# Reordered attention pipeline: new step order, weighted sums issued in two halves per cycle, and maximum subtraction split over two row groups of the PE array

A Trainium2 kernel in Tile, reviewed for correctness before it was run.

## The reference

~~~python
import numpy as np
import jax
import jax.numpy as jnp
def _softmax(x, axis=-1):
    return jax.nn.softmax(x, axis=axis)
def _gelu(x):
    return jax.nn.gelu(x, approximate=True)
def _silu(x):
    return jax.nn.silu(x)
def _sigmoid(x):
    return jax.nn.sigmoid(x)
def _layernorm(x, axis=-1, eps=1e-05):
    m = jnp.mean(x, axis=axis, keepdims=True)
    v = jnp.var(x, axis=axis, keepdims=True)
    return (x - m) / jnp.sqrt(v + eps)
def _scatter_add(tgt, idx, src, axis=0):
    return tgt.at[idx].add(src)
def _segment_sum(src, seg, n):
    return jax.ops.segment_sum(src, seg, n)
kernel_name = 'mk_prb_d1_jaxref_r8_bee50d'
def setup_inputs(seed: int=0):
    np.random.seed(seed)
    _w = jnp.asarray
    def _L0_attn_setup():
        import jax, jax.numpy as jnp
        import numpy as np
        import math
        D = 128
        H = 16
        DH = D // H
        def sinusoidal_pe(length, d):
            pos = jnp.arange(length, dtype=jnp.float32)[:, None]
            div = jnp.exp(jnp.arange(0, d, 2, dtype=jnp.float32) * (-math.log(10000.0) / d))
            ang = pos * div
            return jnp.stack([jnp.sin(ang), jnp.cos(ang)], axis=-1).reshape(length, d)
        def _relative_shift(pos_score):
            B, Hh, S1, S2 = pos_score.shape
            padded = jnp.concatenate([jnp.zeros((B, Hh, S1, 1), pos_score.dtype), pos_score], axis=-1)
            padded = padded.reshape(B, Hh, S2 + 1, S1)
            return padded[:, :, 1:].reshape(B, Hh, S1, S2)
        key = jax.random.key(seed)
        ks = jax.random.split(key, 12)
        s = 0.02
        x = jax.random.normal(ks[0], (2, 256, D), dtype=jnp.float32)
        return {'x': x, 'ln_g': jnp.ones((D,), jnp.float32), 'ln_b': jnp.zeros((D,), jnp.float32), 'Wq': jax.random.normal(ks[1], (D, D), jnp.float32) * s, 'bq': jnp.zeros((D,), jnp.float32), 'Wk': jax.random.normal(ks[2], (D, D), jnp.float32) * s, 'bk': jnp.zeros((D,), jnp.float32), 'Wv': jax.random.normal(ks[3], (D, D), jnp.float32) * s, 'bv': jnp.zeros((D,), jnp.float32), 'Wp': jax.random.normal(ks[4], (D, D), jnp.float32) * s, 'Wo': jax.random.normal(ks[5], (D, D), jnp.float32) * s, 'bo': jnp.zeros((D,), jnp.float32), 'u_bias': jax.random.normal(ks[6], (H, DH), jnp.float32) * 0.05, 'v_bias': jax.random.normal(ks[7], (H, DH), jnp.float32) * 0.05}
    _L0_attn_in = _L0_attn_setup()
    def _L0_ffn_setup():
        import jax, jax.numpy as jnp
        import numpy as np
        import math
        D_IN = 128
        FEATURES = (512, 512, 128)
        BATCH, SEQ = (8, 256)
        def _conn_dense(kernel_bool, x):
            w = jnp.where(kernel_bool, jnp.float32(1.0), jnp.float32(-1.0))
            return x @ w
        key = jax.random.key(seed)
        kx, kk0, kk1, kk2 = jax.random.split(key, 4)
        x = jax.random.normal(kx, (BATCH, SEQ, D_IN), dtype=jnp.float32)
        k0 = jax.random.randint(kk0, (2 * D_IN, FEATURES[0]), 0, 2).astype(jnp.bool_)
        k1 = jax.random.randint(kk1, (FEATURES[0], FEATURES[1]), 0, 2).astype(jnp.bool_)
        k2 = jax.random.randint(kk2, (FEATURES[1], FEATURES[2]), 0, 2).astype(jnp.bool_)
        s0 = jnp.asarray(1.0 / math.sqrt(2 * D_IN), dtype=jnp.float32)
        s1 = jnp.asarray(1.0 / math.sqrt(FEATURES[0]), dtype=jnp.float32)
        s2 = jnp.asarray(1.0 / math.sqrt(FEATURES[1]), dtype=jnp.float32)
        return {'x': x, 'k0': k0, 'k1': k1, 'k2': k2, 's0': s0, 's1': s1, 's2': s2}
    _L0_ffn_in = _L0_ffn_setup()
    _d = {'L0_attn_x': _L0_attn_in['x'], 'L0_attn_ln_g': _L0_attn_in['ln_g'], 'L0_attn_ln_b': _L0_attn_in['ln_b'], 'L0_attn_Wq': _L0_attn_in['Wq'], 'L0_attn_bq': _L0_attn_in['bq'], 'L0_attn_Wk': _L0_attn_in['Wk'], 'L0_attn_bk': _L0_attn_in['bk'], 'L0_attn_Wv': _L0_attn_in['Wv'], 'L0_attn_bv': _L0_attn_in['bv'], 'L0_attn_Wp': _L0_attn_in['Wp'], 'L0_attn_Wo': _L0_attn_in['Wo'], 'L0_attn_bo': _L0_attn_in['bo'], 'L0_attn_u_bias': _L0_attn_in['u_bias'], 'L0_attn_v_bias': _L0_attn_in['v_bias'], 'L0_ffn_k0': _L0_ffn_in['k0'], 'L0_ffn_k1': _L0_ffn_in['k1'], 'L0_ffn_k2': _L0_ffn_in['k2'], 'L0_ffn_s0': _L0_ffn_in['s0'], 'L0_ffn_s1': _L0_ffn_in['s1'], 'L0_ffn_s2': _L0_ffn_in['s2']}
    _x0 = _d['L0_attn_x']
    _d['L0_attn_x'] = jax.random.normal(jax.random.fold_in(jax.random.key(seed), 1), (16, 512, 128), dtype=_x0.dtype)
    del _x0
    return _d
def reference(L0_attn_x, L0_attn_ln_g, L0_attn_ln_b, L0_attn_Wq, L0_attn_bq, L0_attn_Wk, L0_attn_bk, L0_attn_Wv, L0_attn_bv, L0_attn_Wp, L0_attn_Wo, L0_attn_bo, L0_attn_u_bias, L0_attn_v_bias, L0_ffn_k0, L0_ffn_k1, L0_ffn_k2, L0_ffn_s0, L0_ffn_s1, L0_ffn_s2):
    def _L0_attn_ref(x, ln_g, ln_b, Wq, bq, Wk, bk, Wv, bv, Wp, Wo, bo, u_bias, v_bias):
        import jax, jax.numpy as jnp
        import numpy as np
        import math
        D = 128
        H = 16
        DH = D // H
        def sinusoidal_pe(length, d):
            pos = jnp.arange(length, dtype=jnp.float32)[:, None]
            div = jnp.exp(jnp.arange(0, d, 2, dtype=jnp.float32) * (-math.log(10000.0) / d))
            ang = pos * div
            return jnp.stack([jnp.sin(ang), jnp.cos(ang)], axis=-1).reshape(length, d)
        def _relative_shift(pos_score):
            B, Hh, S1, S2 = pos_score.shape
            padded = jnp.concatenate([jnp.zeros((B, Hh, S1, 1), pos_score.dtype), pos_score], axis=-1)
            padded = padded.reshape(B, Hh, S2 + 1, S1)
            return padded[:, :, 1:].reshape(B, Hh, S1, S2)
        B, S, Dm = x.shape
        dh = Dm // H
        scale = dh ** (-0.5)
        pe = sinusoidal_pe(S, Dm)
        mu = jnp.mean(x, axis=-1, keepdims=True)
        var = jnp.var(x, axis=-1, keepdims=True)
        xn = (x - mu) / jnp.sqrt(var + 1e-05) * ln_g + ln_b
        q = (xn @ Wq + bq).reshape(B, S, H, dh)
        k = (xn @ Wk + bk).reshape(B, S, H, dh)
        v = (xn @ Wv + bv).reshape(B, S, H, dh)
        p = (pe @ Wp).reshape(S, H, dh)
        content = jnp.einsum('bihd,bjhd->bhij', q + u_bias, k)
        pos = jnp.einsum('bihd,jhd->bhij', q + v_bias, p)
        pos = _relative_shift(pos)
        attn = jax.nn.softmax((content + pos) * scale, axis=-1)
        head = jnp.einsum('bhij,bjhd->bihd', attn, v).reshape(B, S, Dm)
        return head @ Wo + bo
    def _L0_ffn_ref(x, k0, k1, k2, s0, s1, s2):
        import jax, jax.numpy as jnp
        import numpy as np
        import math
        D_IN = 128
        FEATURES = (512, 512, 128)
        BATCH, SEQ = (8, 256)
        def _conn_dense(kernel_bool, x):
            w = jnp.where(kernel_bool, jnp.float32(1.0), jnp.float32(-1.0))
            return x @ w
        h = jnp.concatenate([x, -x], axis=-1)
        h = s0 * _conn_dense(k0, h)
        h = jax.nn.relu(h) * 2
        h = s1 * _conn_dense(k1, h)
        h = jax.nn.relu(h) * 2
        h = s2 * _conn_dense(k2, h)
        return h
    x = L0_attn_x
    xn = _layernorm(x, axis=-1)
    x = x + _L0_attn_ref(xn, L0_attn_ln_g, L0_attn_ln_b, L0_attn_Wq, L0_attn_bq, L0_attn_Wk, L0_attn_bk, L0_attn_Wv, L0_attn_bv, L0_attn_Wp, L0_attn_Wo, L0_attn_bo, L0_attn_u_bias, L0_attn_v_bias) + _L0_ffn_ref(xn, L0_ffn_k0, L0_ffn_k1, L0_ffn_k2, L0_ffn_s0, L0_ffn_s1, L0_ffn_s2)
    return x
_drawn_inputs = setup_inputs
def setup_inputs(seed=0):
    import zlib
    import numpy as np
    out = dict(_drawn_inputs(seed))
    spreads = {'L0_attn_ln_g': (1.0, 0.6),
     'L0_attn_ln_b': (0.0, 0.8),
     'L0_attn_bq': (0.0, 0.8),
     'L0_attn_bk': (0.0, 2.0),
     'L0_attn_bv': (0.0, 0.8),
     'L0_attn_bo': (0.0, 0.333)}
    factors = {'L0_attn_Wq': 8.0,
     'L0_attn_Wk': 8.0,
     'L0_attn_Wv': 8.0,
     'L0_attn_Wp': 8.0,
     'L0_attn_Wo': 5.584,
     'L0_attn_u_bias': 8.0,
     'L0_attn_v_bias': 8.0}
    for name, (base, spread) in spreads.items():
        noise = np.random.default_rng([zlib.crc32(name.encode()), seed]).standard_normal(out[name].shape)
        drawn = base * np.exp(spread * noise) if base else spread * noise
        out[name] = jnp.asarray(drawn.astype(out[name].dtype))
    for name, factor in factors.items():
        out[name] = (out[name] * factor).astype(out[name].dtype)
    return out
~~~

## The kernel before

This version passed the check below.

Parts that the change does not touch are left out, as marked.

~~~python
import math
from contextlib import ExitStack, nullcontext
import concourse.bass as bass
import concourse.tile as tile
from concourse import mybir
from concourse.masks import make_identity
from concourse._compat import with_exitstack
F32 = mybir.dt.float32
F32R = mybir.dt.float32r
F16 = mybir.dt.float16
BF16 = mybir.dt.bfloat16
U8 = mybir.dt.uint8
I32 = mybir.dt.int32
AF = mybir.ActivationFunctionType
ALU = mybir.AluOpType
AX = mybir.AxisListType
B, S, D, H, DH = 16, 512, 128, 16, 8
P = 128
NC = S // P
DF = 512
NF = DF // P
VW = DH + 1
EPS = 1e-5
ORDERED = {mybir.EngineType.PE, mybir.EngineType.DVE, mybir.EngineType.Activation}
NU = P // 4
UL = 8
NL = NU // UL
UP = NU // 2
NQ = S // 4
LO_OFF, UP_OFF = S - 4, P - 4
WIN = LO_OFF + P
WIND = UP_OFF + P
PAD = P + 1
STEPS = "N0- A0 B0 G1- H1- X0- F0 Y0- T1- N1- V G0 X1- A1 Y1- H0 T0 B1 F1"
L0, L1 = 96, 96 + DH
_OTHERS = ((slice(0, L0), slice(0, L0)), (slice(L1, P), slice(L0, P - DH)))
EARLY = 9
ORDER = (*_OTHERS, (slice(L0, L1), slice(P - DH, P)))
LN_MAX = 11.5
X_MUL, W0_MUL, W1_MUL = 2.0 ** 11, 2.0 ** -4, 2.0 ** -9
def next_place(places, shape):
    tile, at = places
    n = math.prod(shape)
    places[1] += n
    dims = " ".join(f"d{i}" for i in range(len(shape)))
    sizes = {f"d{i}": m for i, m in enumerate(shape)}
    return tile[:, at : at + n].rearrange(f"p ({dims}) -> p {dims}", **sizes)
def attention_order():
    cycles = UP // 2
    last = H * NU // 2
    for c in range(last + 1 + cycles):
        for step in STEPS.split():
            if step == "V":
                if c > cycles:
                    yield "V", *divmod(c - 1 - cycles, cycles)
                elif c < cycles:
                    yield "W", c
                continue
            late = step.endswith("-")
            if late <= c < last + late:
                yield step[0], 2 * (c - late) + int(step[1])
@with_exitstack
def rel_attention_and_binary_ffn(
    ctx: ExitStack,
    tc: tile.TileContext,
    x,
    ln_g,
    ln_b,
    Wq,
    bq,
    Wk,
    bk,
    Wv,
    bv,
    Wp,
    Wo,
    bo,
    u_bias,
    v_bias,
    k0,
    k1,
    k2,
    s0,
    s1,
    s2,
    peT,
    out,
):
    nc = tc.nc
    scale = DH ** -0.5
    const = ctx.enter_context(tc.tile_pool(name="const", bufs=1))
    dram = ctx.enter_context(tc.tile_pool(name="dram", bufs=1, space=bass.MemoryType.DRAM))
    def cst(name, shape, dt=F32):
        return const.tile(shape, dt, tag=name, name=name)
    def scr(name, shape, dt):
        return dram.tile(shape, dt, tag=name, name=name)
    qu_scr = scr("qu_scr", [4, DH * H, B // 2, 2, S, 2], F16)
    qv_scr = scr("qv_scr", [4, DH * H, 5, NL, NC, UL, B], F16)
    k_scr = scr("k_scr", [4, DH * H, B, S], F16)
    p_scr = scr("p_scr", [4, DH * H, 2, WIN + 4], F16)
    pd_scr = scr("pd_scr", [4, DH * H, 2, 2, WIND + 1], F16)
    v_scr = scr("v_scr", [P, B, H, NC * VW], F32)
    sum_scr = scr("sum_scr", [H, DH, B, 2 * P], F32)
    rden_scr = scr("rden_scr", [H, B, 2 * P], F32)
    early_scr = scr("early_scr", [EARLY * DH, B, 2 * P], F32)
    res_scr = scr("res_scr", [B, S, D], F32)
    Q_PARTS, P_PARTS, K_PARTS = ((0, 3), (1, 2)), ((0, 2), (1, 3)), ((0, 2), (1, 3))
    ident = cst("ident", [P, P])
    ident_b = cst("ident_b", [P, P], BF16)
    sel = cst("sel", [P, P])
    wo_sb = cst("wo_sb", [P, D])
    e_scale = cst("e_scale", [P, 1])
    f_c = cst("f_c", [P, 1])
    k_flat = [cst(f"k_{n}", [P, 4 * S + 2], F16) for n in range(2)]
    k_t = [t[:, : 4 * S].rearrange("p (g j) -> p g j", g=4) for t in k_flat]
    win = [cst(f"win_{n}", [P, 2, WIN], F16) for n in range(2)]
# ... lines 117 to 122 left out
    early = ctx.enter_context(tc.tile_pool(name="early", bufs=1))
    wk = ctx.enter_context(tc.tile_pool(name="wk", bufs=2))
    psa = ctx.enter_context(tc.tile_pool(name="psa", bufs=1, space=bass.MemoryType.PSUM))
    e_t = [None, early.tile([P, B, NC, NC, 64], F32, tag="e_1", name="e_1")]
    a_t = psa.tile([P, 2, 2 * P], F32, tag="a", name="a_t")
    a_flat = a_t.rearrange("p g i -> p (g i)")
    sums = [early.tile([P, B, 2 * P], F32, tag="sums", name="sums")]
    spare = sums[0].rearrange("p b (n i) -> p (b n i)", n=2).rearrange("p (n i) -> p n i", i=S)
    places = [e_t[1].bitcast(F16).rearrange("p b c a i -> p (b c a i)"), 0]
    def load_head(h, m):
        src = p_scr.rearrange("t (d h) s j -> (t d) h s j", h=H)[:, h]
        src_d = pd_scr.rearrange("t (d h) s n j -> (t d) h s n j", h=H)[:, h]
        def load(n):
            rows_n = slice(32 * n, 32 * n + 32)
            nc.sync.dma_start(
                k_t[m][rows_n], k_scr.rearrange("t (d h) b j -> (t d) h b j", h=H)[:, h, n::4, :]
# ... lines 139 to 145 left out
    def load_queries(h, l):
# ... lines 147 to 149 left out
        def load(n):
            rows_n = slice(32 * n, 32 * n + 32)
            nc.sync.dma_start(
                qc_t[m][rows_n, :, n // 2].rearrange("p g i m -> p g (i m)"),
# ... lines 154 to 164 left out
    with ExitStack() as pre:
        setup = pre.enter_context(tc.tile_pool(name="setup", bufs=1))
        work = pre.enter_context(tc.tile_pool(name="work", bufs=2))
        psp = pre.enter_context(tc.tile_pool(name="psp", bufs=1, space=bass.MemoryType.PSUM))
        q_banks = psp.tile([P, 2, S], F32, tag="q", name="q_banks")
        p_banks = [psp.tile([P, S], F32, tag=f"p_{n}", name=f"p_{n}") for n in range(5)]
        F_BANKS = (2, 3, 4)
        turns = {}
        def psw(name, banks=(0, 1)):
            turns[banks] = turns.get(banks, 0) + 1
            return p_banks[banks[turns[banks] % len(banks)]]
        def sts(name, shape, dt=F32):
            return setup.tile(shape, dt, tag=name, name=name)
# ... lines 178 to 184 left out
        XB = 6
        RB = 3
        SPAN = 13.4
        def load_x(b):
            xn_all[b] = work.tile([P, NC, D], F32, tag="xn", name=f"xn_{b}", bufs=XB)
# ... lines 190 to 225 left out
        make_identity(nc, ident)
        nc.gpsimd.tensor_copy(ident_b, ident)
        nc.gpsimd.tensor_copy(
            sel.rearrange("p (r w) -> p r w", w=32),
            ident.rearrange("p (r w) -> p r w", w=32)[:, :, DH : DH + 1].to_broadcast([P, 4, 32]),
        )
        st1 = sts("st1", [P, B, NC, 2])
        once = cst("once", [P, B, NC])
        def norm(b):
            xn = xn_all[b]
            for c in range(NC):
                bn = work.tile([P, 6], F32, tag="bn", name=f"bn_{b}_{c}", bufs=4)
# ... lines 238 to 240 left out
            v, r, t = (
                work.tile([P, 2, NC], F32, tag=name, name=f"{name}_{b}")
                for name in ("var", "root", "step")
            )
            nc.vector.tensor_scalar(v[:, 0], var, EPS, None, ALU.add)
# ... lines 246 to 274 left out
        for t in range(NF):
            nc.scalar.activation(
                w1_sb[:, t, :], k1_r[:, t, :], AF.Identity, bias=w_mul[:, 2:3], scale=w_mul[:, 1:2]
            )
        def last_weights():
# ... lines 280 to 282 left out
            nc.vector.tensor_scalar(f_c, f_c, 4.0 / (X_MUL * W0_MUL * W1_MUL), None, ALU.mult)
            nc.scalar.activation(w2_sb, k2_r, AF.Copy, bias=-1.0, scale=2.0)
        wq_d, wk_d, wp_d = (sts(name, [P, D]) for name in ("wq_d", "wk_d", "wp_d"))
        rows_d = sts("rows_d", [4, 2, P])
# ... lines 287 to 292 left out
        def vectors():
# ... lines 294 to 300 left out
            for n in range(2):
                nc.tensor.transpose(pt[:, 4 * n : 4 * n + 4], rows_d[:, n], ident[:4, :4])
            nc.tensor.transpose(pt[:, 8:10], gb, ident[:2, :2])
            with tc.issue_after(first_split[0].ins):
                nc.vector.tensor_copy(cols, pt[:, :10])
# ... lines 306 to 325 left out
        def powers():
            pb = psw("bounds")
            w = w_abs.rearrange("p n d -> p (n d)")
            nc.tensor.matmul(pb[:, : 2 * D], lhsT=ab[:, 0], rhs=w[:, : 2 * D], start=True, stop=False)
            nc.tensor.matmul(
                pb[:, : 2 * D],
                lhsT=ab[:4, 1],
                rhs=rows_abs.rearrange("p n d -> p (n d)"),
                start=False,
                stop=True,
            )
            nc.tensor.matmul(
                pb[:, 2 * D : 3 * D], lhsT=ab[:, 1], rhs=w[:, 2 * D :], start=True, stop=True
            )
            nc.vector.tensor_reduce(bmax[:, 0:1], pb[:, :D], AX.X, ALU.max)
# ... lines 341 to 347 left out
            for t, mul in ((wp_d, k_mul), (wq_d, q_mul), (wk_d, k_mul)):
                nc.vector.tensor_scalar(t, t, mul, None, ALU.mult)
            nc.vector.tensor_tensor(e_scale, bmax[:, 0:1], bmax[:, 1:2], ALU.mult)
            nc.vector.tensor_scalar(e_scale, e_scale, 2.0 ** -26 * scale, None, ALU.mult)
            for n in range(2):
                nc.vector.tensor_scalar(
# ... lines 354 to 356 left out
        def positions():
            pp = psw("pp")
            nc.tensor.matmul(pp, lhsT=wp_d, rhs=pe_sb, start=True, stop=True)
            hi, lo = [t[:, PAD : PAD + S] for t in p_half]
            nc.scalar.copy(hi, pp)
# ... lines 362 to 392 left out
        def halves_to(src, n, hi, lo):
            nc.scalar.activation(hi, src, AF.Identity, bias=b_cols[:, n : n + 1])
            for r in range(4) if len(src.shape) == 4 else [slice(None)]:
                nc.vector.scalar_tensor_tensor(
                    lo[:, r], src[:, r], b_cols[:, n : n + 1], hi[:, r], ALU.add, ALU.subtract
                )
        def transposed2(b):
            pt = psw(f"pt2_{b}")
            for c in range(NC):
                nc.tensor.transpose(pt[:, c * P : (c + 1) * P], xn_all[b][:, c, :], ident)
            acts[b, 0] = [parts(b, 0)]
            split(pt, *acts[b, 0][0], relu=False)
            flipped[b] = pt
            if b + XB < B:
# ... lines 407 to 409 left out
        def with_bias(b):
            x2T[b] = x2T_places[b % 4]
            nc.scalar.activation(x2T[b], flipped.pop(b), AF.Identity, bias=b_c, scale=g_c)
        def project_q(b):
            for n in range(2):
                nc.tensor.matmul(
                    q_banks[:, n],
                    lhsT=wq_d,
                    rhs=x2T[b + n].rearrange("p (a l m) -> p l a m", a=NC, l=NL),
                    start=True,
                    stop=True,
                )
            halves_to(q_banks, 0, *qu_b)
# ... lines 423 to 430 left out
        def project_k(b):
            pk = psw(f"pk_{b}")
            nc.tensor.matmul(pk, lhsT=wk_d, rhs=x2T[b], start=True, stop=True)
            hv = [work.tile([P, S], F16, tag=f"hv{m}", name=f"hv{m}_{b}", bufs=3) for m in range(2)]
            halves_to(pk, 2, *hv)
# ... lines 436 to 438 left out
        def project_v(b):
            pv = psw(f"pv_{b}")
            for c in range(NC):
                nc.tensor.matmul(
                    pv[:, c * D : (c + 1) * D],
                    lhsT=x2T[b][:, c * P : (c + 1) * P],
                    rhs=wv_sb,
                    start=True,
                    stop=True,
                )
            vb = v_b[b % 2]
# ... lines 450 to 471 left out
        LAST = B - 1
        last_parts = {n: [[next_place(places, [S]) for _ in range(2)] for _ in range(NF)] for n in (1, 2)}
        last_res = next_place(places, [2 * S]).bitcast(F32)
        def split(src, hi, lo, relu):
# ... lines 476 to 478 left out
            else:
                nc.scalar.activation(hi, src, AF.Copy, scale=X_MUL)
                nc.vector.scalar_tensor_tensor(lo, src, X_MUL, hi, ALU.mult, ALU.subtract)
        def parts(b, layer, f=0):
            if b == LAST and layer > 0:
                return last_parts[layer][f]
            if layer == 0 and b % 6 < 2:
                both = spare[:, b % 6].bitcast(F16).rearrange("p (m i) -> p m i", m=2)
                return [both[:, m] for m in range(2)]
            return [
                work.tile([P, S], F16, tag=f"h{layer}{m}", name=f"h{layer}{m}_{b}_{f}", bufs=(4, 5, 4)[layer])
                for m in "hl"
            ]
        def ffn_products(b, layer, f, ph, ms=range(2)):
# ... lines 493 to 495 left out
            for m in ms:
                for t in range(n):
                    nc.tensor.matmul(
                        ph,
                        lhsT=w[:, t, f * P : (f + 1) * P],
                        rhs=h[t][m],
                        start=(m == 0 and t == 0),
                        stop=(m == 1 and t == n - 1),
                    )
        def ffn_split(b, layer, f, ph):
            part = parts(b, layer + 1, f)
            last = split(ph, *part, relu=True)
            if (b, layer, f) == (0, 0, NF - 1):
                first_split.append(last)
# ... lines 510 to 514 left out
        def ffn_residual(b):
# ... lines 516 to 518 left out
            last = nc.gpsimd.tensor_tensor(
                rows_of, rows_of, bo_sb.unsqueeze(1).to_broadcast([P, NC, D]), ALU.add
            )
            if 2 <= b < 10:
# ... lines 523 to 525 left out
            acts[b, 3] = res
        def ffn_last(b, cs=range(NC)):
            h = acts[b, 2]
            before = None
            for c in cs:
                with tc.issue_after(before.ins) if before else nullcontext():
                    for m in range(2):
                        for t in range(NF):
                            before = nc.tensor.matmul(
                                a_flat[:, c * D : (c + 1) * D],
                                lhsT=h[t][m][:, c * P : (c + 1) * P],
                                rhs=w2_sb[:, t, :],
                                start=(m == 0 and t == 0),
                                stop=(m == 1 and t == NF - 1),
                            )
        def ffn_out(b):
# ... lines 542 to 544 left out
            for c in range(NC):
                cs = slice(c * D, (c + 1) * D)
                nc.vector.scalar_tensor_tensor(
                    res[:, cs], a_flat[:, cs], by_row[:, c : c + 1], res[:, cs], ALU.mult, ALU.add
                )
            nc.sync.dma_start(
                res_scr[b].rearrange("(c p) d -> p c d", p=P), res.rearrange("p (c d) -> p c d", c=NC)
            )
        def biases():
            pt = psw("pt_bias")
            nc.tensor.matmul(
                pt[:, :D], lhsT=bv_col.to_broadcast([P, P]), rhs=wo_sb, start=True, stop=True
            )
            nc.vector.tensor_tensor(bo_sb, pt[:, :D], bo_sb, ALU.add)
# ... lines 559 to 565 left out
        for f in range(1, NF):
            for m in range(2):
                beside.append(lambda f=f, m=m: ffn_products(LAST, 1, f, a_flat, [m]))
            beside.append(lambda f=f: split_beside(f))
        for cs in ((0, 1), (2, 3)):
            beside.append(lambda cs=cs: ffn_last(LAST, cs))
        beside.append(lambda: ffn_out(LAST))
        queue = [
# ... lines 574 to 595 left out
        queue.append(next_quads)
        rate, turn = len(queue) / (SPAN * 5), 0.0
        stores = [[lambda: quads_stored(0)], load_head(0, 0), load_queries(0, 0)]
        stores += [[lambda: quads_stored(1)], load_queries(0, 1)]
        def more():
            nonlocal turn
            turn += rate
            if not queue:
                for do in stores.pop(0) if stores else ():
                    do()
            while turn >= 1 and queue:
                queue.pop(0)()
                turn -= 1
        transposed2(0)
        for f in range(NF):
            ffn_layer(0, 0, f)
            if f == 0:
                queue.pop(0)()
        last_weights()
        for b in range(LAST):
            for f in range(NF):
                ffn_layer(b, 1, f)
                more()
            for f in range(NF):
                ffn_layer(b + 1, 0, f)
            more()
            for n in ((0, 1), (2, 3))[b] if b < 2 else (b + 2,):
                if n < B:
# ... lines 624 to 628 left out
    big = big_end.enter_context(tc.tile_pool(name="big", bufs=1))
    with ExitStack() as att:
        ps = att.enter_context(tc.tile_pool(name="ps", bufs=1, space=bass.MemoryType.PSUM))
        s_t = [
            [ps.tile([P, 2, NC, 4, B], F32, tag=f"s_{n}_{m}", name=f"s_{n}_{m}") for m in range(2)]
            for n in range(3)
        ]
        t_t = ps.tile([P, 4, 2, P], BF16, tag="t", name="t_t")
        t_bank = t_t.rearrange("p n f i -> p (n f i)").bitcast(F32).rearrange("p (g i) -> p g i", g=2)
        manual = ExitStack()
        manual.enter_context(tc.manual_schedule(engines=ORDERED))
        def scores(n, half, st):
            side_m, u = st["m"], st["u"]
            sp = st["ps"][half]
            blocks = sp.rearrange("p c a r b -> p (c a) r b")
            kt = k_t[side_m]
            m = (u // UL) % 2
            qc = qc_t[m].rearrange("p g n (a i) m -> p g n a i m", a=NC)
            qp, qd = qp_t[m], qd_t[m]
            ul = u % UL
            for c in (2 * half, 2 * half + 1):
                for g in range(4):
                    nc.tensor.matmul(
                        sp[:, c % 2, :, :, 4 * g : 4 * g + 4].rearrange("p a r (n m) -> p n (a r) m", m=2),
                        lhsT=kt[:, g, c * P : (c + 1) * P],
                        rhs=qc[:, g, :, :, 4 * ul : 4 * ul + 4].rearrange("p n a r m -> p n a (r m)"),
                        start=(c % 2 == 0 and g == 0),
                        stop=False,
                        skip_group_check=True,
                    )
            for side, off, dist in ((0, LO_OFF, range(-1, -NC, -1)), (1, UP_OFF, range(1, NC))):
                for d in dist:
                    cs = [c for c in (2 * half, 2 * half + 1) if 0 <= c - d < NC]
                    if not cs:
                        continue
                    x0 = (cs[0] % 2) * NC + cs[0] - d
                    y0 = off + d * P - 4 * u
                    nc.tensor.matmul(
                        blocks[:, x0 : x0 + (NC + 1) * (len(cs) - 1) + 1 : NC + 1],
                        lhsT=win[side_m][:, side, y0 : y0 + P],
                        rhs=qp[:, side, :, cs[0] - d : cs[-1] - d + 1, ul, :].rearrange(
                            "p r a b -> p a r b"
                        ),
                        start=False,
                        stop=False,
                        skip_group_check=True,
                    )
            for t in range(2):
                x0 = 2 * half
                nc.tensor.matmul(
                    blocks[:, x0 : x0 + NC + 2 : NC + 1, 2 * t : 2 * t + 2],
                    lhsT=win_d[side_m][:, t, UP_OFF - 4 * u : WIND - 4 * u],
                    rhs=qd[:, t, :, 2 * half : 2 * half + 2, ul, :].rearrange("p r a b -> p a r b"),
                    start=False,
                    stop=False,
                    skip_group_check=True,
                )
        def flat(t):
            return t.rearrange("p c a r b -> p c (a r b)")
        def max_first(n, st):
            st["max"] = wk.tile([P, 2 * P], BF16, tag="m", name=f"m_{n}", bufs=3)
            nc.vector.tensor_reduce(
                st["max"], flat(st["ps"][0]).rearrange("p c x -> p x c"), AX.X, ALU.max
            )
        def max_second(n, st, c):
            nc.vector.tensor_tensor(st["max"], flat(st["ps"][1])[:, c], st["max"], ALU.max)
        def transposed(n, st):
            st["pt"] = t_t[:, 0]
            for f in range(2):
                nc.tensor.transpose(st["pt"][:, f, :], st["max"][:, f * P : (f + 1) * P], ident_b)
        def max_over_rows(n, st):
            st["nm"] = wk.tile([P, 2], BF16, tag="nm", name=f"nm_{n}")
            nc.vector.tensor_reduce(st["nm"], st["pt"], AX.X, ALU.max, negate=True)
        def exponentials(n, st, half):
            for f in range(2):
                nc.tensor.matmul(
                    flat(st["ps"][half])[:, :, f * P : (f + 1) * P],
                    lhsT=st["nm"][:, f : f + 1].to_broadcast([P, P]),
                    rhs=ident_b.unsqueeze(1).to_broadcast([P, 2, P]),
                    start=False,
                    stop=(f == 1),
                    skip_group_check=True,
                )
            i0 = 4 * (st["u"] % UP)
            cs = slice(2 * half, 2 * half + 2)
            nc.scalar.activation(
                st["eT"][:, :, cs, :, i0 : i0 + 4].rearrange("p b c a r -> p (c a) b r"),
                st["ps"][half].rearrange("p c a r b -> p (c a) b r"),
                AF.Exp,
                scale=e_scale,
            )
        def weighted(pair, k):
            half, g, c = k // (2 * NC), k // NC % 2, k % NC
            if g == 0 and c == 0:
                pair[half] = wk.tile([P, 2, 2 * P], F32, tag="av", name=f"av_{pair['n']}_{half}")
            at_end = pair["n"] == 2 * H - 1
            bank = free_bank if at_end and g else a_t
            for r in range(4):
                b = 8 * half + 2 * r + g
                v0 = (b * NC + c) * VW
                nc.tensor.matmul(
                    bank[32 * r : 32 * r + VW, g],
                    lhsT=v_t[pair["m"]][:, v0 : v0 + VW],
                    rhs=pair["eT"][:, b, c],
                    start=(c == 0),
                    stop=(c == NC - 1),
                    skip_group_check=True,
                )
            if c == NC - 1:
                nc.scalar.copy(pair[half][:, g], bank[:, g])
        free_bank = s_t[2][0].rearrange("p c a r b -> p c (a r b)")
        all_sums = sums[0]
        def rows_of_head(h):
            f0 = L0 if h == H - 1 else h * DH if h * DH < L0 else (h + 1) * DH
            return slice(f0, f0 + DH)
        def last_sums(pair, half, g):
            av = pair[half][:, g]
            dens = t_bank[:, 1]
            nc.tensor.matmul(dens, lhsT=sel, rhs=av, start=True, stop=True)
            inv = wk.tile([P, 2 * P], F32, tag="o", name=f"inv_{pair['n']}_{half}_{g}")
            nc.vector.reciprocal(inv, dens)
            nc.vector.tensor_tensor(av, av, inv, ALU.mult)
        def moved(pair, half, gs, engines):
            for r in range(4):
                b = 8 * half + 2 * r
                engines[r % len(engines)].dma_start(
                    all_sums[rows_of_head(pair["h"]), b + gs[0] : b + gs[-1] + 1],
                    pair[half][32 * r : 32 * r + DH, gs[0] : gs[-1] + 1],
                )
        def side_queue(n):
            return nc.gpsimd if n < 2 * H - 3 else nc.sync
        def stored_sums(pair, half):
            h, up, n = pair["h"], pair["up"], pair["n"]
            av, queue = pair[half], side_queue(n)
            den = wk.tile([P, S // 32], F32, tag="den", name=f"den_{n}_{half}", bufs=4)
            queue.dma_start(den, av[DH::32].rearrange("p g i -> p (g i)"))
            for r in range(4):
                b = 8 * half + 2 * r
                queue.dma_start(sum_scr[h, :, b : b + 2, :], av[32 * r : 32 * r + DH])
            bs = slice(8 * half, 8 * half + 8)
            def inverted():
                nc.vector.reciprocal(den, den)
                return inverse_stored() if n == 2 * H - 2 else inverse_stored
            def inverse_stored():
                queue.dma_start(rden_scr[h, bs].rearrange("b (q m) -> (b q) m", q=16), den)
                if half == 1:
                    return lambda: divided(pair, B)
                if n == 2 * H - 2:
                    return lambda: divided(pair, B // 2)
            return inverted
        def divided(pair, nb):
            h, up, queue = pair["h"], pair["up"], side_queue(pair["n"])
            raw, rden = (
                wk.tile([P, 2 * P], F32, tag=name, name=f"{name}_{pair['n']}", bufs=1)[: DH * nb]
                for name in ("raw", "rden")
            )
            queue.dma_start(raw, sum_scr[h, :, :nb])
            queue.dma_start(rden, rden_scr[h, :nb].unsqueeze(0).to_broadcast([DH, nb, 2 * P]))
            nc.gpsimd.tensor_tensor(raw, raw, rden, ALU.mult)
            if up and h < EARLY:
                dst = early_scr[h * DH : (h + 1) * DH]
            else:
# ... lines 791 to 793 left out
            return stored
        def half_rows(a, up, m, bs=slice(0, B)):
            return a[bs].rearrange("b (k m u i) d -> m u i (b k) d", k=2, m=2, u=2)[m, up]
        def res_rows(t, up, b, store=None):
            for m in range(2):
                rows_m = t[64 * m : 64 * m + 64].rearrange("p (k d) -> p k d", d=D)
                if store is None:
                    nc.sync.dma_start(rows_m, half_rows(res_scr, up, m, slice(b, b + 1)))
                else:
                    nc.sync.dma_start(half_rows(out, up, m, slice(b, b + 1)), rows_m)
        first_res = {}
        def load_first(b):
            if b < B:
                first_res[b] = wk.tile([P, 2 * P], F32, tag="o", name=f"o_{b}")
                res_rows(first_res[b], 0, b)
        def products(dst, b):
            for x in range(2):
                nc.tensor.matmul(
                    dst[:, x * D : (x + 1) * D],
                    lhsT=all_sums[:, b, x * P : (x + 1) * P],
                    rhs=wo_sb,
                    start=True,
                    stop=True,
                )
        def first_output(b, free):
            products(a_t[:, free], b)
            def added():
                t = first_res.pop(b)
                nc.vector.tensor_tensor(t, a_t[:, free], t, ALU.add)
                res_rows(t, 0, b, store=True)
                load_first(b + 2)
            return added
# ... lines 826 to 829 left out
        def load_last():
            for bs in (slice(0, B // 2), slice(B // 2, B)):
                for m in range(2):
                    nc.sync.dma_start(
                        last_res[64 * m : 64 * m + 64, bs].rearrange("p b (k d) -> p (b k) d", d=D),
                        half_rows(res_scr, 1, m, bs),
                    )
        def last_output(b0, step):
            out_banks.append(out_banks.pop(0))
            po = out_banks[-1].rearrange("p (b i) -> p b i", b=2)
            bs = slice(b0, b0 + step + 1, step)
            for x in range(2):
                products(po[:, x], b0 + step * x)
            nc.vector.tensor_tensor(last_res[:, bs], po, last_res[:, bs], ALU.add)
            for b in (b0, b0 + step) if step > 1 else (slice(b0, b0 + 2),):
                b = b if step == 1 else slice(b, b + 1)
                for m in range(2):
                    (nc.sync, nc.scalar)[m].dma_start(
                        half_rows(out, 1, m, b),
                        last_res[64 * m : 64 * m + 64, b].rearrange("p b (k d) -> p (b k) d", d=D),
                    )
        e_t[0] = big.tile([P, B, NC, NC, 64], F32, tag="e_0", name="e_0")
        loads = [(h, 2 * up + l) for up in range(2) for h in range(H) for l in range(2)]
        units, pairs, later, due, filled, loading, outputs = {}, {}, [], [], [], [], []
        quads_stored(2)
        for op, n, *k in attention_order():
            if op == "A":
                pair = n // UP
                up, h = divmod(pair, H)
                u = UP * up + n % UP
                if n % UP == 0:
                    pairs[pair] = {"n": pair, "h": h, "up": up, "m": pair % 2, "eT": e_t[pair % 2]}
                if n == 2:
                    quads_stored(3)
                units[n] = {"m": pair % 2, "u": u, "eT": pairs[pair]["eT"], "ps": s_t[n % 3]}
                scores(n, 0, units[n])
                nl = n // UL + 1
                if n % UL == 1 and 2 <= nl < len(loads):
                    loading += load_queries(*loads[nl])
                if n % UP == 1 and nl + 1 < len(loads):
                    loading += load_head(loads[nl + 1][0], (n // UP + 1) % 2)
                if n % UP == 4:
                    loading.append(lambda h=h, m=n // UP % 2: load_values(h, m))
                for _ in range(min(2, len(loading))):
                    loading.pop(0)()
            elif op == "B":
                scores(n, 1, units[n])
                if n % 2 and outputs:
                    filled.append(first_output(*outputs.pop(0)))
            elif op == "F":
                max_first(n, units[n])
                if filled and n % 2 and n > UP * H:
                    filled.pop()()
                if n % 2 == 0:
                    due = [more for more in (do() for do in due) if more]
            elif op in "GH":
                max_second(n, units[n], "GH".index(op))
            elif op == "T":
                transposed(n, units[n])
            elif op == "N":
                max_over_rows(n, units[n])
            elif op == "X":
                exponentials(n, units[n], 0)
                if filled and n % 2 == 0 and n < UP * H:
                    filled.pop()()
            elif op == "Y":
                exponentials(n, units.pop(n), 1)
            elif op == "W":
                beside.pop(0)()
                if n % 2 == 1:
                    filled.append(beside.pop(0))
            else:
                k, pair = k[0], pairs[n]
                if n == 2 * H - 2 and k == 3:
                    manual.close()
                    manual.enter_context(tc.manual_schedule(engines=ORDERED | {mybir.EngineType.SP}))
                if n == 2 * H - 1 or (n == 2 * H - 2 and k == 7):
                    due = [more for more in (do() for do in due) if more]
                if n == 2 * H - 1 and k == 0:
                    last_sums(pairs[n - 1], 1, 1)
                    moved(pairs[n - 1], 1, (0, 1), [nc.sync])
                for m in range(2):
                    weighted(pair, 2 * k + m)
                if n == 2 * H - 1:
                    if k % 2 == 0 and k:
                        last_sums(pair, *divmod(k // 2 - 1, 2))
                    continue
                if k == 0 and n == H + 1:
                    load_first(0)
                    load_first(1)
                if k % 4 == 3 and H < n < H + 9:
                    outputs.append((2 * (n - H - 1) + k // 4, 0))
                if k == 1 and n == H + 11:
                    nc.sync.dma_start(all_sums[: EARLY * DH], early_scr)
                if n < 2 * H - 2:
                    if k % 4 == 2 and later:
                        due.append(later.pop(0))
                    if k % 4 == 3:
                        later.append(stored_sums(pair, k // 4))
                elif k in (2, 4):
                    due.append(later.pop(0))
                elif k == 3:
                    later.append(stored_sums(pair, 0))
                    load_last()
                elif k == 6:
                    last_sums(pair, 1, 0)
        pair = pairs[2 * H - 1]
        moved(pair, 0, (0, 1), [nc.sync, nc.scalar])
        last_output(0, 1)
        last_sums(pair, 1, 1)
        moved(pair, 1, (0,), [nc.sync, nc.scalar])
        last_output(2, 1)
        moved(pair, 1, (1,), [nc.sync, nc.scalar])
        last_output(4, 1)
        last_output(6, 1)
        for b in (8, 12, 9, 13):
            last_output(b, 2)
        manual.close()
    big_end.close()
_NAMES = [
    "L0_attn_x", "L0_attn_ln_g", "L0_attn_ln_b", "L0_attn_Wq", "L0_attn_bq", "L0_attn_Wk",
    "L0_attn_bk", "L0_attn_Wv", "L0_attn_bv", "L0_attn_Wp", "L0_attn_Wo", "L0_attn_bo",
    "L0_attn_u_bias", "L0_attn_v_bias", "L0_ffn_k0", "L0_ffn_k1", "L0_ffn_k2", "L0_ffn_s0",
    "L0_ffn_s1", "L0_ffn_s2",
]
def _encoding():
    import numpy as np
    div = np.exp(np.arange(0, D, 2, dtype=np.float32) * np.float32(-math.log(10000.0) / D))
    ang = (np.arange(S, dtype=np.float32)[:, None] * div.astype(np.float32)).astype(np.float64)
    pe = np.stack([np.sin(ang), np.cos(ang)], axis=-1).reshape(S, D)
    return np.ascontiguousarray(pe.T.astype(np.float32))
def kernel(**inputs):
    import numpy as _np
    import concourse.bacc as _bacc
    import concourse.tile as _tile
    from concourse import mybir as _mybir
    from concourse.bass_utils import run_bass_kernel_spmd as _run
    nc = _bacc.Bacc("TRN2", target_bir_lowering=False, num_devices=1)
    arrays, args = {}, []
    def give(name, a):
        arrays[name] = a
        args.append(nc.dram_tensor(name, a.shape, _mybir.dt.from_np(a.dtype), kind="ExternalInput").ap())
    for name in _NAMES:
        a = _np.ascontiguousarray(inputs[name])
        give(f"in_{name}_dram", a)
    give("const_peT_dram", _encoding())
    args.append(nc.dram_tensor("out_0_dram", (B, S, D), F32, kind="ExternalOutput").ap())
# ... lines 977 to 981 left out
~~~

## The change

The change re-interleaves the software pipeline so that PE, DVE and ACT each find ready work sooner. Both halves of a unit's exponentials become one step `Z`, and the weighted sums are spread over two places per cycle, `V0` and `V1`. The matmuls that add the negated maximum are cut from K=128 to pairs of K=64 on the upper and lower partitions. The two members of a pair go to different PSUM banks, so they can run side by side in the array.

~~~diff
--- before.py
+++ after.py
@@ -30,9 +30,9 @@
 LO_OFF, UP_OFF = S - 4, P - 4
 WIN = LO_OFF + P
 WIND = UP_OFF + P
 PAD = P + 1
-STEPS = "N0- A0 B0 G1- H1- X0- F0 Y0- T1- N1- V G0 X1- A1 Y1- H0 T0 B1 F1"
+STEPS = "A0 G1- H1- Z0- F0 V0 T1- B0 N1- G0 H0 A1 Z1- F1 V1 T0 N0 B1"
 L0, L1 = 96, 96 + DH
 _OTHERS = ((slice(0, L0), slice(0, L0)), (slice(L1, P), slice(L0, P - DH)))
 EARLY = 9
 ORDER = (*_OTHERS, (slice(L0, L1), slice(P - DH, P)))
@@ -49,12 +49,12 @@
     cycles = UP // 2
     last = H * NU // 2
     for c in range(last + 1 + cycles):
         for step in STEPS.split():
-            if step == "V":
+            if step[0] == "V":
                 if c > cycles:
-                    yield "V", *divmod(c - 1 - cycles, cycles)
-                elif c < cycles:
+                    yield "V", *divmod(c - 1 - cycles, cycles), int(step[1])
+                elif c < cycles and step == "V0":
                     yield "W", c
                 continue
             late = step.endswith("-")
             if late <= c < last + late:
@@ -698,26 +698,31 @@
                 nc.tensor.transpose(st["pt"][:, f, :], st["max"][:, f * P : (f + 1) * P], ident_b)
         def max_over_rows(n, st):
             st["nm"] = wk.tile([P, 2], BF16, tag="nm", name=f"nm_{n}")
             nc.vector.tensor_reduce(st["nm"], st["pt"], AX.X, ALU.max, negate=True)
-        def exponentials(n, st, half):
+        def exponentials(n, st):
+            banks = [flat(t) for t in st["ps"]]
             for f in range(2):
-                nc.tensor.matmul(
-                    flat(st["ps"][half])[:, :, f * P : (f + 1) * P],
-                    lhsT=st["nm"][:, f : f + 1].to_broadcast([P, P]),
-                    rhs=ident_b.unsqueeze(1).to_broadcast([P, 2, P]),
-                    start=False,
-                    stop=(f == 1),
-                    skip_group_check=True,
-                )
+                for turn in range(2):
+                    for m in range(2):
+                        rows_m = slice(64 * m, 64 * m + 64)
+                        nc.tensor.matmul(
+                            banks[(m + turn) % 2][:, :, f * P + 64 * m : f * P + 64 * m + 64],
+                            lhsT=st["nm"][rows_m, f : f + 1].to_broadcast([64, P]),
+                            rhs=ident_b[rows_m, rows_m].unsqueeze(1).to_broadcast([64, 2, 64]),
+                            start=False,
+                            stop=(f == 1 and turn == 1),
+                            skip_group_check=True,
+                        )
             i0 = 4 * (st["u"] % UP)
-            cs = slice(2 * half, 2 * half + 2)
-            nc.scalar.activation(
-                st["eT"][:, :, cs, :, i0 : i0 + 4].rearrange("p b c a r -> p (c a) b r"),
-                st["ps"][half].rearrange("p c a r b -> p (c a) b r"),
-                AF.Exp,
-                scale=e_scale,
-            )
+            for half in range(2):
+                cs = slice(2 * half, 2 * half + 2)
+                nc.scalar.activation(
+                    st["eT"][:, :, cs, :, i0 : i0 + 4].rearrange("p b c a r -> p (c a) b r"),
+                    st["ps"][half].rearrange("p c a r b -> p (c a) b r"),
+                    AF.Exp,
+                    scale=e_scale,
+                )
         def weighted(pair, k):
             half, g, c = k // (2 * NC), k // NC % 2, k % NC
             if g == 0 and c == 0:
                 pair[half] = wk.tile([P, 2, 2 * P], F32, tag="av", name=f"av_{pair['n']}_{half}")
@@ -887,33 +892,34 @@
             elif op == "T":
                 transposed(n, units[n])
             elif op == "N":
                 max_over_rows(n, units[n])
-            elif op == "X":
-                exponentials(n, units[n], 0)
+            elif op == "Z":
+                exponentials(n, units.pop(n))
                 if filled and n % 2 == 0 and n < UP * H:
                     filled.pop()()
-            elif op == "Y":
-                exponentials(n, units.pop(n), 1)
             elif op == "W":
                 beside.pop(0)()
                 if n % 2 == 1:
                     filled.append(beside.pop(0))
             else:
-                k, pair = k[0], pairs[n]
-                if n == 2 * H - 2 and k == 3:
+                (k, m), pair = k, pairs[n]
+                if m:
+                    weighted(pair, 2 * k + 1)
+                    if n == 2 * H - 1:
+                        if k % 2 == 0 and k:
+                            last_sums(pair, *divmod(k // 2 - 1, 2))
+                        continue
+                if n == 2 * H - 2 and k == 3 and not m:
                     manual.close()
                     manual.enter_context(tc.manual_schedule(engines=ORDERED | {mybir.EngineType.SP}))
-                if n == 2 * H - 1 or (n == 2 * H - 2 and k == 7):
-                    due = [more for more in (do() for do in due) if more]
-                if n == 2 * H - 1 and k == 0:
-                    last_sums(pairs[n - 1], 1, 1)
-                    moved(pairs[n - 1], 1, (0, 1), [nc.sync])
-                for m in range(2):
-                    weighted(pair, 2 * k + m)
-                if n == 2 * H - 1:
-                    if k % 2 == 0 and k:
-                        last_sums(pair, *divmod(k // 2 - 1, 2))
+                if not m:
+                    if n == 2 * H - 1 or (n == 2 * H - 2 and k == 7):
+                        due = [more for more in (do() for do in due) if more]
+                    if n == 2 * H - 1 and k == 0:
+                        last_sums(pairs[n - 1], 1, 1)
+                        moved(pairs[n - 1], 1, (0, 1), [nc.sync])
+                    weighted(pair, 2 * k)
                     continue
                 if k == 0 and n == H + 1:
                     load_first(0)
                     load_first(1)
~~~

## The check

The check is the build for the chip, then a run in the instruction-level simulator with its race detector on. The run must end, and the outputs must be finite and agree with the reference within bounds. The ways it can end:

A. it passes
B. a data race: two accesses to the same memory (SBUF, PSUM or DRAM) that nothing orders, a PSUM bank conflict among them
C. a semaphore race: a wait that different increments can meet, or an increment or clear that is not ordered with a wait and can change what the wait sees
D. deadlock or hang: instructions wait on each other for ever, whether the build finds the cycle, the simulator stops, or the run times out
E. NaN or inf turns up in an output or on the way
F. wrong values: finite, but they differ from the reference by more than the check allows
G. a read of memory that was never written or still holds another tile's data, or an access out of bounds
H. the build refuses the kernel: no space, an operand or instruction that the hardware rules do not allow, or a check of the builder such as low-precision accumulation
I. the chip stops the program with an error

## The review, before the run

**New order.** With e and o the even and odd units of cycle c, and a prime for the cycle before, the order is: A(e), G(o'), H(o'), Z(e'), F(e), V0, T(o'), B(e), N(o'), G(e), H(e), A(o), Z(o'), F(o), V1, T(e), N(e), B(o).

**Score banks `s_t[n % 3]`.** A(2c) reuses the banks of unit 2c-3, whose Z ran in cycle c-1. A(2c+1) reuses those of 2c-2, whose Z0- comes earlier in cycle c. Safe.

**Tags `m` (3 slots) and `nm` (2 slots).** At most two `m` tiles are live. N1- reuses a slot released by Z1- of the previous cycle. N0 reuses one released by Z0- of this cycle. `t_t[:, 0]` goes T1-, N1-, T0, N0. Safe.

**`e_t`.** Pair p's last Z is in cycle 8p+8 and its sums run in 8p+9 to 8p+16. The next writer is Z0- in 8p+17. Safe.

**Maximum subtraction.** For each f, the four (bank, m) combinations occur once. Each adds `nm[64m+x, f]` to its own 64 columns of both blocks, with `start=False` onto written bits. The last matmul per bank carries `stop`. Values are right.

The second and third matmuls use different row groups and both write bank 1; the fourth and the next f's first both write bank 0. The Trainium skill's page "PSUM — Partial Sum Buffer" says different row tiles must not access one bank at once. That is a hardware doubt; same-bank dependency tracking and in-order PE issue make a report here less likely.

**Start-up work on `a_flat`.** `W` is yielded only at `V0`, so there are 8 trips. They take 8 entries directly and 4 through `filled`, 12 in all. Z0- of the next cycle pops `filled` before the next `W`. Safe.

**Tail.** For pair 31, `last_sums` still runs after the odd half of k = 2, 4, 6. `stored_sums` runs only after `weighted(pair, 2 * k + 1)`. The move of the SP engine into the manual schedule stays before `weighted` at k=3. Safe.

**`a_t[:, 0]` in the second pass: least trust.** `first_output(b, 0)` writes `products(a_t[:, free], b)` at B1, and returns `added`, the DVE reader. `added` is popped only by `if filled and n % 2 and n > UP * H` in F, that is at F1. The pop in Z requires `n < UP * H`, so it does not help here.

- In the old order `B1 F1` stood last in the cycle. Products and `added` therefore ran back to back, before the next V.
- In the new order F1 comes before B1, so `added` waits until F1 of the next cycle. That cycle's V0 comes before its F1.

With numbers, for pair 17:
1. V1 at k=3 falls in cycle 148 and appends `(0, 0)`. B1 of cycle 148 writes batch 0's products into `a_t[:, 0]`.
2. V0 of cycle 149 has k=4, m=0 and calls `weighted(pair, 8)`. That gives half 1, g = 0, c = 0.
3. It writes `bank[32 * r : 32 * r + VW, g]` with `start=True`, which replaces rows 32r to 32r+8 of all 256 columns.
4. F1 of cycle 149 (unit 299) then runs `nc.vector.tensor_tensor(t, a_t[:, free], t, ALU.add)` and stores the result.

Case k=7 does the same with the next pair's `weighted(pair, 0)`, which also has g = 0. So all 16 batches are hit: 36 of 128 partitions, 72 of 512 sequence rows each, about 14% of the output.

Those rows hold an unnormalised sum over the first 128 keys, including a row of exponential sums, in place of the attention projection.

Every access is ordered by tracked dependencies, so the race detector has nothing to report. All the memory is written and finite. A read in mid-group already occurs for the scores under `skip_group_check=True`. The error is far above rounding, since the lost term is a full output term.

**Chances.** A 3%, B 7%, C 1%, D 3%, E 1%, F 80%, G 1%, H 3%, I 1%.

Forecast: F

## The result

The version failed with a data race.

~~~text
PsumBankConflict: PSUM bank conflict (core 0): PE WRITE(s_0_1_3030) and the earlier PE WRITE(s_0_1_3030) both use PSUM bank 2, partitions 0-31, and nothing orders them: the earlier instruction is PE instruction #2516 and engine PE is only synchronized with PE instructions through #2456. PSUM collision: two Tensor Engine matmuls from different row tiles (stationary operands at SBUF partitions 64 and 0, tiling mode 64x128) write the same PSUM bank quadrant (partitions 0-127 and 0-127) without ordering. The PE array runs different row tiles of one tiling mode concurrently; on trn2 this is NRT error 1004 (PSUM_COLLISION) at 4 or more fp32 columns per matmul and silently wrong sums at 1-2 columns. Order the two with a semaphore wait, or put them on different banks. (neuron-cc's scheduler fences such pairs, in a pass concourse does not run; Tile serializes the accesses to each PSUM bank.)
Prior Instruction I-3154 :  PE Matmult out=[dt.float32@s_0_1_3030_set+64:[[512, 128], [256, 2], [1, 64]]] in=[dt.bfloat16@ident_b_71_set+8256:[[128, 64], [0, 2], [1, 64]], dt.bfloat16@nm_0_3107_set+128:[[2, 64], [0, 128]]] start_tensor_calc=False stop_tensor_calc=False tile_size=(64, 128) tile_position=(64, 0) ldweights=False 
Current Instruction I-3155 :  PE Matmult out=[dt.float32@s_0_1_3030_set:[[512, 128], [256, 2], [1, 64]]] in=[dt.bfloat16@ident_b_71_set:[[128, 64], [0, 2], [1, 64]], dt.bfloat16@nm_0_3107_set:[[2, 64], [0, 128]]] start_tensor_calc=False stop_tensor_calc=False tile_size=(64, 128) tile_position=(0, 0) ldweights=False 
~~~

## Why

**The fault.** It lies in the new loop of `exponentials`. `rows_m = slice(64 * m, 64 * m + 64)` cuts the contraction to 64 partitions, so `m` selects one of two row tiles of the PE array. `banks[(m + turn) % 2]` selects the PSUM bank. The eight matmuls of one unit come out in this order:

| # | f, turn, m | rows from | bank |
|---|---|---|---|
| 1 | 0, 0, 0 | 0 | 0 |
| 2 | 0, 0, 1 | 64 | 1 |
| 3 | 0, 1, 0 | 0 | 1 |
| 4 | 0, 1, 1 | 64 | 0 |
| 5 | 1, 0, 0 | 0 | 0 |
| 6 | 1, 0, 1 | 64 | 1 |
| 7 | 1, 1, 0 | 0 | 1 |
| 8 | 1, 1, 1 | 64 | 0 |

Within one `turn` the two members use different banks. Across the turn boundary they do not. Numbers 2 and 3 come from different row tiles and share a bank, and so do 4 and 5, and 6 and 7.

**The message is the pair 2, 3 of unit 0.** The prior matmul reads `nm_0` at +128, which is row 64 of a 2-wide tile with f = 0. It reads `ident_b` at +8256, which is 64 * 128 + 64, and writes `s_0_1` from column 64. The current one reads both operands at offset 0 and writes `s_0_1` from column 0. Both have `tile_size=(64, 128)`, with tile positions (64, 0) and (0, 0). Unit 0 reaches its exponentials at step `Z0-` of cycle 1.

The columns are disjoint and the sums are meant to be independent, but the conflict is over bank and quadrant, not bytes. Program order is no ordering here. The Trainium skill's page "TensorE: Matmul & The Clock Gate" says that matmuls of different row groups start about 4 ns apart and run together.

**No wait lies between them.** PE is known to be synchronised only through #2456, and the prior matmul is #2516. From the transposes of `T0` to matmul 2 the code issues B of unit 1 (14 matmuls), A of unit 2 (14) and two of `Z`: 30 in all. If each counts as a weight load plus a matmul, that is 60 instructions, exactly the gap. The last synchronisation would then be the wait for `nm`, which DVE makes from those transposes. This counting rule is inferred.

**Repair (not run).** No repaired version is shown. A small one keeps step `Z` and restores the former matmul for each bank and each f. Its operands are `lhsT=st["nm"][:, f : f + 1].to_broadcast([P, P])` and `rhs=ident_b.unsqueeze(1).to_broadcast([P, 2, P])`, with `stop=(f == 1)`. Every such matmul spans all 128 rows, so there are no two row tiles to collide. By reading, that removes the cause of this message.

Nothing shown says that reordering the 64-row matmuls alone would cure it. Each bank takes writes from both row groups, and the message asks for a semaphore wait between such writes or for different banks.

**Lines with no part in this message.** `STEPS`, the split of `V` into `V0` and `V1`, and the reshaped dispatch decide when `Z` runs, not how it tiles.

**Not settled.**
- The run stopped in cycle 1, so nothing later was exercised. By reading, the new order still lets `weighted` overwrite `a_t[:, 0]` before `added` reads it, from cycle 149. That would need its own repair, for instance calling the closure from `first_output` at once at step B (not run).
- The message says that the framework serializes the accesses to each PSUM bank, yet this pair got no wait. Nothing shown says whether `manual_schedule` or the shared engine is the reason.
- It is also not shown whether 1 and 4, which are not adjacent, would be reported.

## On a chip

Yes, it would do harm. The Trainium skill's page "PSUM — Partial Sum Buffer" gives, as measured on trn2, error 1004 for two TensorE writes from different row tiles of one tiling mode into one bank and quadrant at four or more fp32 columns; each matmul here writes 2 × 64 = 128 columns. The tool message says the same; this kernel itself was not run on a chip.

## The review in hindsight

The review found the exact pair: "The second and third matmuls use different row groups and both write bank 1". It then set it aside with "That is a hardware doubt; same-bank dependency tracking and in-order PE issue make a report here less likely", and gave B 7%.

Two things were assumed there. One was that in-order issue keeps row tiles apart, although the change cuts K to 64 precisely so that the two members overlap in the array. The other was that tracking would put a wait between two instructions of one engine; no line shows such a wait. The later sentence "Every access is ordered by tracked dependencies, so the race detector has nothing to report" stands in the part on `a_t[:, 0]`; read for the whole kernel, it states the assumption as a fact.

The PSUM page that the review had already named counts the case as a measured error, and the check lists PSUM bank conflicts under B. Had the pair been counted as a fault, asking which fault comes first would have settled the letter: `Z0-` of unit 0 runs in cycle 1, while the `a_t[:, 0]` overwrite begins in cycle 149.

The reasoning on `a_t[:, 0]` still stands by reading, but the run did not reach it and does not confirm it.

## What to carry to other kernels

When a matmul is cut to K=64 or K=32 so that pieces run side by side, list the pieces in issue order with row tile and PSUM bank, and compare every two that no semaphore wait separates, across every loop boundary and not only inside the intended pair. Different row tiles of one tiling mode must not write one bank and quadrant without a semaphore wait or an explicit drain between them, even at disjoint columns; PE program order does not count as either. When two faults are in sight, work out which is reached first.
